# Cross-attention, ternary-weight feed-forward, then a gated second attention

A Trainium2 kernel in raw Bass, and a series of changes to it. Each change is traced through the code, then its result is given.

The kernel handles 16 blocks of 128 tokens in software-pipelined phases, with one instruction stream per engine and explicit semaphores as the only order between them. In the first phase, groups of two blocks are normalised and projected, and each q and k product is split into three bf16 parts held in `qpart` and `kpart`, which rotate over three sets. The sync engine stores the parts to DRAM scratch and loads them back as 96-row stacks in `qst` and `kst`, four slots each, counted on `a_ld`. The attention phase scores each stack twice, once for the row maximum and once shifted by it, then applies the exponential, multiplies by v and updates `X`. Later phases run the ternary feed-forward and a second attention, and they reuse the bytes of the part buffers and stacks once semaphores show that these are free.

## The inputs

The reference program's inputs, by name, type and shape:

~~~text
x: float32 [16, 128, 256]
ctx_1024: float32 [16, 128, 256]
L0_xattn_Wq: float32 [256, 256]
L0_xattn_Wk: float32 [256, 256]
L0_xattn_Wv: float32 [256, 256]
L0_xattn_Wo: float32 [256, 256]
L0_ffn_ln1_g: float32 [256]
L0_ffn_ln1_b: float32 [256]
L0_ffn_w1: float32 [1024, 256]
L0_ffn_b1: float32 [1024]
L0_ffn_ln2_g: float32 [1024]
L0_ffn_ln2_b: float32 [1024]
L0_ffn_w2: float32 [256, 1024]
L0_ffn_b2: float32 [256]
L1_xattn_ifgate_w: float32 [16, 768]
L1_xattn_ifgate_b: float32 [16]
L1_xattn_outnorm_w: float32 [256]
L1_ffn_weight: float32 [256, 256]
L1_ffn_gate_w: float32 [8, 256]
L1_ffn_lora_U: float32 [8, 16, 256]
L1_ffn_lora_V: float32 [8, 256, 16]
~~~

## The kernel

This version passes the check below. Parts that the changes do not touch are left out, as marked.

~~~python
from contextlib import ExitStack
import concourse.bass as bass
from concourse import mybir
F32 = mybir.dt.float32
BF16 = mybir.dt.bfloat16
ALU = mybir.AluOpType
ACT = mybir.ActivationFunctionType
AX_X = mybir.AxisListType.X
NB, S, D = 16, 128, 256
KC = D // 128
H0, DH0 = 16, 16
H1, DH1 = 8, 32
F = 1024
FC = F // 128
E, R = 8, 16
ER = E * R
NM = D + ER + E
EPS = 1e-5
MAGIC = 12582912.0
PARTS = 3
STACK = 6 * DH0
LOADED = 6 * 16
STORED = 2 * 16
GP = 2
SETS = 3
NG = NB // GP
SETS_STORED = [len(range(i, NG, SETS)) * STORED for i in range(SETS)]
class Turn:
    def __init__(self, b, slot, used):
        self.b, self.slot, self.used = b, slot, used
def peeled(t, n, unroll, stages):
    return [Turn(b, b % unroll, b // unroll) if 0 <= b < n else None for b in range(t, t - stages, -1)]
def pipeline(eng, n, unroll, stages, turn, head=4, first=0, tail=True):
    for t in range(first, n + stages - 1 if tail else n):
        turn(*peeled(t, n, unroll, stages))
def done(eng, sem, at, count, per=1, extra=0):
    if isinstance(at.b, int) and per * (at.b + count) + extra <= 0:
        return
    eng.wait_ge(sem, (at.b + count) * per + extra)
class Chain:
    def __init__(self, eng, sem, per):
        self.eng, self.sem, self.per = eng, sem, per
    def start(self, at):
        self.base, self.n = at.b * self.per, 0
    def mark(self, ins):
        self.n += 1
        ins.then_inc(self.sem, 1)
        return self.base + self.n
    def link(self, ins):
        self.eng.wait_ge(self.sem, self.mark(ins))
    def end(self):
        assert self.n == self.per, (self.n, self.per)
def build(nc, A):
    ctx = ExitStack()
    with ctx:
        def sb(name, shape, dt=F32):
            return ctx.enter_context(nc.sbuf_tensor(name, shape, dt))
        def sem(name):
            return ctx.enter_context(nc.semaphore(name))
        scr_q = nc.dram_tensor("scr_q", [NG, PARTS, GP, 128, KC * S], BF16, kind="Internal").ap()
        scr_k = nc.dram_tensor("scr_k", [NG, PARTS, GP, 128, KC * S], BF16, kind="Internal").ap()
        X = sb("X", [128, NB, D])
        CTXT = sb("CTXT", [128, KC, NB * S])
        QT = sb("QT", [128, KC, NB * S])
# ... lines 65 to 76 left out
        upper = sb("upper", [128, 128]); maskb = sb("maskb", [128, 128], BF16)
        onesf = sb("onesf", [128, 128]); mhalf = sb("mhalf", [128, H1])
        sel = sb("sel", [128, PARTS, NB, 4, H1], BF16)
        rowsel = sb("rowsel", [128, 4 * H1], BF16)
        wabs = sb("wabs", [128, 2]); wmean = sb("wmean", [128, 2])
        wscale = sb("wscale", [128, 2])
        spare = sb("spare", [128, 2])
        st = [sb(f"st{i}", [128, 12]) for i in range(2)]
        mv = [sb(f"mv{i}", [128, GP, 2]) for i in range(2)]
        ve = [sb(f"ve{i}", [128, GP]) for i in range(2)]
        rs = [sb(f"rs{i}", [128, GP]) for i in range(2)]
        lnb = [sb(f"lnb{i}", [128, GP, D]) for i in range(2)]
        lnT = [sb(f"lnT{i}", [128, KC, GP * S]) for i in range(2)]
        qpart = [sb(f"qpart{i}", [128, PARTS, GP, KC * S], BF16) for i in range(SETS)]
        kpart = [sb(f"kpart{i}", [128, PARTS, GP, KC * S], BF16) for i in range(SETS)]
        rest = [sb(f"rest{i}", [128, KC * GP * S]) for i in range(2)]
        flatq = QT[:].rearrange("p c t -> p (c t)").bitcast(BF16).rearrange("p (n h t) -> p n h t", n=4, h=H0)
        qst = [sb(f"qst{i}", [128, H0, S], BF16)[:] for i in range(2)] + [flatq[:, i] for i in range(2)]
        kst = [sb(f"kst{i}", [128, H0, S], BF16)[:] for i in range(2)] + [flatq[:, 2 + i] for i in range(2)]
        vx = [sb(f"vx{i}", [128, H0, 32]) for i in range(2)]
        pT = sb("pT", [128, 4, 512])
        negm = [sb(f"negm{i}", [128, H0], BF16) for i in range(2)]
        yT = sb("yT", [128, 512]); rl = sb("rl", [128, H0])
        yb = sb("yb", [128, D]); yT2 = sb("yT2", [128, KC, S])
        PS = ctx.enter_context(nc.psum_tensor("PS", [128, 8, 512], F32))
        s_wqk = sem("qk_weights_loaded"); s_w = sem("other_weights_loaded")
        s_wvo = sem("vo_weights_loaded"); s_w12 = [sem(f"ffn_weights_loaded{i}") for i in range(2)]
        s_const = sem("constants_ready"); s_cc = sem("constants_chain")
        s_wq = sem("weight_means_chain"); s_tq = sem("ternary_chain"); s_sr = sem("rows_scaled"); s_rows = sem("first_rows_loaded"); s_rows2 = sem("other_rows_loaded")
        s_wsum = sem("weight_sums_ready"); s_wtot = sem("weight_totals_ready")
        s_tern = sem("ternary_ready")
        p_x = [sem(f"p_x_loaded{i}") for i in range(4)]
        p_st = sem("p_stats_chain"); p_ve = sem("p_variance_ready"); p_rs = sem("p_rstd_ready")
        p_ln = sem("p_ln_ready"); p_tr = sem("p_ln_transposed"); p_lnT = sem("p_lnT_ready")
        p_q = sem("p_q_projected"); p_k = sem("p_k_projected"); p_hi = sem("p_hi_ready")
        p_rest = sem("p_rest_ready"); p_mid = sem("p_mid_ready"); p_parts = sem("p_parts_ready"); p_low = sem("p_lo_k_ready")
        p_stored = [sem(f"p_parts_stored{i}") for i in range(SETS)]
        a_ld = [sem(f"a_stacks_loaded{i}") for i in range(4)]
        a_s1 = sem("a_scores_for_max"); a_mx = sem("a_max_taken")
        a_s2 = sem("a_scores_shifted"); a_e = sem("a_exp_ready")
        a_pv = sem("a_pv_done"); a_vm = sem("a_v_projected"); a_v = sem("a_v_ready")
        a_yT = sem("a_yT_ready"); a_t4 = sem("a_y_transposed"); a_rl = sem("a_recip_chain")
        a_y = sem("a_y_ready"); a_t2 = sem("a_y_transposed_back"); a_yT2 = sem("a_y_columns_ready")
        a_o = sem("a_out_projected"); a_x = sem("a_x_updated")
        ctxT_v = A["ctxT"].rearrange("(c p) t -> p c t", p=128)
        x_v = A["x"].rearrange("b t d -> t b d")
        def chunks(w):
            return w.rearrange("(c p) n -> p c n", p=128)
        hb = 2 * [pT[:, 2 * i:2 * i + 2, :].rearrange("p a n -> p (a n)") for i in range(2)]
        gl = 2 * [qst[i].rearrange("p h t -> p (h t)").bitcast(F32) for i in range(2)]
        n2 = 2 * [kst[i].rearrange("p h t -> p (h t)").bitcast(F32) for i in range(2)]
        flat2 = w2f[:].rearrange("p c n -> p (c n)")
        u2 = flat2[:, 0:F]
        h2T = sb("h2T", [128, FC, S], BF16)
        junk = sb("junk", [128, 2])
        t1 = sb("t1", [128, D])
        homes = [buf[:].rearrange("p n j x -> p (n j x)").bitcast(F32) for buf in qpart[0:2] + kpart[0:2]]
        homes += [buf[:].rearrange("p j x -> p (j x)") for buf in lnb]
        u1 = [home[:, i * D:(i + 1) * D] for home in homes for i in range(home.shape[1] // D)]
        hT = sb("hT", [128, KC, S], BF16)
        sm1 = [sb(f"sm1_{i}", [128, 16]) for i in range(2)]
# ... lines 138 to 145 left out
        PRET = w1f[:].rearrange("p c n -> p (c n)")[0:2 * H1, :]
# ... lines 147 to 163 left out
        resg = sb("resg", [128, S])
        part = sb("gpart", [128, PARTS, S], BF16)
        Atok = sb("Atok", [128, NB, H1]); MPARTS = sb("MPARTS", [128, 4, S], BF16)
        gcol = sb("gcol", [2 * H1, 1]); warm = sb("warm", [128, 1])
# ... lines 168 to 202 left out
        def _(sp):
            def load_group(g):
                if g >= 4:
                    sp.wait_ge(p_ln, g - 3)
                    sp.wait_ge(p_k, g - 3)
                rows_g, cols_g = slice(g * GP, (g + 1) * GP), slice(g * GP * S, (g + 1) * GP * S)
                sp.dma_start(X[:, rows_g, :], x_v[:, rows_g, :]).then_inc(p_x[g % 4], 16)
                sp.dma_start(CTXT[:, :, cols_g], ctxT_v[:, :, cols_g]).then_inc(p_x[g % 4], 16)
            def load_weights(part):
                if part == 0:
                    sp.dma_start(rows[:, 0:4 * D], A["rows"][0:4 * D].partition_broadcast(128)).then_inc(s_rows, 16)
                elif part == 1:
                    sp.dma_start(w1f[:], chunks(A["w1T"])).then_inc(s_w12[0], 16)
                elif part == 2:
                    sp.dma_start(w2f[:], chunks(A["w2T"])).then_inc(s_w12[1], 16)
                elif part == 3:
                    sp.dma_start(rows[:, 4 * D:], A["rows"][4 * D:].partition_broadcast(128)).then_inc(s_rows2, 16)
                else:
                    sp.dma_start(wg[:], chunks(A["wg"])).then_inc(s_w, 16)
                    sp.dma_start(wd[:], chunks(A["wd"])).then_inc(s_w, 16)
                    sp.dma_start(wlv[:], A["loraV"]).then_inc(s_w, 16)
                    sp.dma_start(gcol[:], A["rows"][4 * D + 3 * F:].unsqueeze(1)).then_inc(s_w, 16)
            def store_parts(g):
                sp.wait_ge(p_low, g + 1)
                sp.wait_ge(p_parts, g + 1)
                for buf, scr in ((qpart, scr_q), (kpart, scr_k)):
                    sp.dma_start(scr[g].rearrange("n j p x -> p (n j) x"),
                                 buf[g % SETS][:].rearrange("p n j x -> p (n j) x")).then_inc(p_stored[g % SETS], 16)
            def load_stacks(at, part=slice(0, 6)):
                done(sp, a_s2, at, -3, 4)
                g = at.b // GP
                sp.wait_ge(p_stored[g % SETS], (g // SETS + 1) * STORED)
                q, k = qst[at.slot], kst[at.slot]
                qd, kd = [scr[at.used * 2 + at.slot // 2, :, at.slot % 2].rearrange("n (i h) x -> i n (h x)", i=DH0)
                          for scr in (scr_q, scr_k)]
                for dst, src in ((q[0:48], qd[:, 0:1].to_broadcast([DH0, 3, H0 * S])), (k[0:48], kd),
                                 (q[48:80], qd[:, 1:2].to_broadcast([DH0, 2, H0 * S])), (k[48:80], kd[:, 0:2]),
                                 (q[80:96], qd[:, 2]), (k[80:96], kd[:, 0]))[part]:
                    sp.dma_start(dst.rearrange("p h t -> p (h t)"), src).then_inc(a_ld[at.slot], 16)
            load_group(0)
            sp.dma_start(wqk[:], chunks(A["wqk"])).then_inc(s_wqk, 16)
            for g in range(1, 4):
                load_group(g)
            for g in range(NG):
                if g + 4 < NG:
                    load_group(g + 4)
                if g == NG - 5:
                    sp.dma_start(wvo[:], chunks(A["wvo"])).then_inc(s_wvo, 16)
                store_parts(g)
                if NG - 5 <= g < NG - 1:
                    first = (g - NG + 5) // 2
                    load_stacks(Turn(first, first, 0), (slice(0, 2), slice(2, 6))[(g - NG + 5) % 2])
            for b in (2, 3):
                load_stacks(Turn(b, b, 0))
            def turn_a(f, _b, _c):
                if f and not (isinstance(f.b, int) and f.b < 4):
                    load_stacks(f)
                if f and f.b in (2, 5, 6, 8, 9):
                    load_weights((2, 5, 6, 8, 9).index(f.b))
            pipeline(sp, NB, 4, 3, turn_a, head=8)
            sp.wait_ge(c_z, 1)
            def load_c(at):
                done(sp, c_pv, at, -1)
                sp.dma_start(vx2[at.slot % 2][:, :, 0:DH1],
                             A["ctx"][at.b].rearrange("t (h e) -> t h e", h=H1)).then_inc(c_ld[at.slot % 2], 16)
            def store_out(at):
                sp.wait_ge(d_o, at.b + 1)
                sp.dma_start(A["out"][at.b], outb[at.slot % 2]).then_inc(d_st[at.slot % 2], 16)
            def turn_cd(n, _a, _b, _c, _e, d):
                if n:
                    load_c(n)
                if d:
                    store_out(d)
            pipeline(sp, NB, 4, 6, turn_cd)
            for i in range(2):
                sp.wait_ge(d_st[i], 16 * NB // 2)
        @block.gpsimd
        def _(pool):
            n = [0]
            def step(ins):
                n[0] += 1
                ins.then_inc(s_cc, 1)
                pool.wait_ge(s_cc, n[0])
# ... lines 286 to 292 left out
            def turn_p(f, _ln, _b):
                if f:
                    pool.wait_ge(p_ve, f.b + 1)
                    done(pool, p_ln, f, -1)
                    gp.tensor_tensor(rs[f.slot % 2][:], ve[f.slot % 2][:], mhalf[:, 0:GP], ALU.pow).then_inc(p_rs, 1)
            pipeline(pool, NG, 4, 3, turn_p)
            pool.wait_ge(p_rs, NG)
            for i in range(2):
                step(gp.memset(vx[i][:, :, DH0:32], 0.0))
                step(gp.memset(vx[i][:, :, DH0:DH0 + 1], 1.0))
            step(gp.memset(onesf[:], 1.0))
            step(gp.tensor_copy(identb[:], identf[:]))
# ... lines 305 to 322 left out
            def scale_rows(i):
                row, by = ((b1r, wscale[:, 0:1]), (ln2g, wmean[:, 1:2]), (ln2b, wmean[:, 1:2]))[i]
                pool.wait_ge(s_rows2, 16)
                pool.wait_ge(s_wq, 3)
                gp.tensor_scalar(row, row, by, None, ALU.mult).then_inc(s_sr, 1)
            def turn_a(_f, _b, _c, d):
                if d:
                    z = sm1[d.slot % 2]
                    pool.wait_ge(l_w, d.b + 1)
                    gp.tensor_tensor(z[:, 3:4], z[:, 2:3], mhalf[:, 0:1], ALU.pow).then_inc(l_r, 1)
                    pool.wait_ge(l_c, d.b * 7 + 4)
                    gp.tensor_tensor(X[:, d.b, :], X[:, d.b, :], b2r, ALU.add).then_inc(l_xb, 1)
                    if 9 <= d.b < 12:
                        scale_rows(d.b - 9)
# ... lines 337 to 381 left out
        def _(dve):
            v = nc.vector
            def take_wait(i=0):
                v.memset(spare[:, i:i + 1], 0.0)
            c1 = Chain(dve, p_st, 2)
            def turn_p(f, a, b, c):
                def parts(at, n):
                    bank, buf = ((4, kpart), (2, qpart))[n]
                    return (PS[:, bank + at.slot % 2, :].rearrange("p (c j t) -> p j c t", c=KC, j=GP),
                            [buf[at.b % SETS][:, i].rearrange("p j (c t) -> p j c t", c=KC) for i in range(PARTS)],
                            rest[n][:].rearrange("p (j c t) -> p j c t", j=GP, c=KC))
                def part_low(n):
                    _product, flat, r4 = parts(c, n)
                    dve.wait_ge(p_mid, c.b * 2 + n + 1)
                    return v.tensor_tensor(flat[2], r4, flat[1], ALU.subtract)
                def part_rest(n):
                    product, flat, r4 = parts(b, n)
                    dve.wait_ge(p_hi, b.b * 2 + n + 1)
                    v.tensor_tensor(r4, product, flat[0], ALU.subtract).then_inc(p_rest, 1)
                if a:
                    dve.wait_ge(p_rs, a.b + 1)
                    done(dve, p_tr, a, -1)
                    for i in range(GP):
                        last = v.tensor_scalar(lnb[a.slot % 2][:, i, :], X[:, a.b * GP + i, :], mv[a.slot % 2][:, i, 0:1],
                                               rs[a.slot % 2][:, i:i + 1], ALU.subtract, ALU.mult)
                    last.then_inc(p_ln, 1)
                if c:
                    part_low(0).then_inc(p_low, 1)
                    part_low(1).then_inc(p_parts, 1)
                if f:
                    dve.wait_ge(p_x[f.slot], 32 * (f.used + 1))
                    c1.start(f)
                    v.bn_stats(st[f.slot % 2][:, 0:6], X[:, f.b * GP, :])
                    f_bn = c1.mark(v.bn_stats(st[f.slot % 2][:, 6:12], X[:, f.b * GP + 1, :]))
                    dve.wait_ge(p_st, f_bn)
                    take_wait()
# ... lines 418 to 423 left out
                if b:
                    done(dve, p_low, b, 0)
                    part_rest(0)
                    done(dve, p_parts, b, 0)
                    part_rest(1)
            pipeline(dve, NG, 4, 4, turn_p)
            k = [0]
            def wlink(ins):
                k[0] += 1
                ins.then_inc(s_wq, 1)
                dve.wait_ge(s_wq, k[0])
            def weight_means():
                dve.wait_ge(s_wtot, 1)
                wlink(v.tensor_scalar(wmean[:], PS[:, 7, 0:2], 1.0 / (D * F), 1e-5, ALU.mult, ALU.max))
                wlink(v.reciprocal(wscale[:], wmean[:]))
                wlink(v.tensor_scalar(least[:], wmean[:, 1:2], 1e-5, None, ALU.mult))
            tq = [0]
            def tlink(ins):
                tq[0] += 1
                ins.then_inc(s_tq, 1)
                dve.wait_ge(s_tq, tq[0])
            def ternary_step(step):
                i = step // 3
                w, q = [t[:].rearrange("p c n -> p (c n)") for t in ((w1f, w1q), (w2f, w2q))[i]]
                if step % 3 == 0:
                    tlink(v.tensor_scalar(w, w, wscale[:, i:i + 1], MAGIC, ALU.mult, ALU.add))
                elif step % 3 == 1:
                    tlink(v.tensor_scalar(w, w, MAGIC, -1.0, ALU.subtract, ALU.max))
                else:
                    v.tensor_scalar(q, w, 1.0, None, ALU.min).then_inc(s_tern, 1)
            def sum_weights():
                dve.wait_ge(s_rows, 16)
                dve.wait_ge(s_w, 16 * 4)
                wlink(v.tensor_scalar(gain, gain, 1.0, None, ALU.add))
                wlink(v.tensor_scalar(wlv[:], wlv[:], 1.0 / R, None, ALU.mult))
                wlink(v.tensor_tensor(wg[:, KC:2 * KC, :], wg[:, KC:2 * KC, :], wg[:, 2 * KC:3 * KC, :], ALU.add))
            cl = Chain(dve, l_c, 7)
            def take_max(f, hg):
                dve.wait_ge(a_s1, f.b * 4 + hg + 1)
                if hg == 0:
                    done(dve, a_s2, f, -1, 4)
                v.tensor_reduce(negm[f.slot % 2][:, 4 * hg:4 * hg + 4], PS[:, 2 + hg % 2, :].rearrange("p (h k) -> p h k", h=4),
                                AX_X, ALU.max, negate=True).then_inc(a_mx, 1)
            def normalise(c):
                y4 = PS[:, 6, :].rearrange("p (h e) -> p h e", h=H0)
                dve.wait_ge(a_t4, c.b + 1)
                v.reciprocal(rl[:], y4[:, :, DH0]).then_inc(a_rl, 1)
                dve.wait_ge(a_rl, c.b + 1)
                done(dve, a_t2, c, 0)
                v.tensor_tensor(yb[:].rearrange("p (h e) -> p h e", h=H0), y4[:, :, 0:DH0],
                                rl[:].unsqueeze(2).to_broadcast([128, H0, DH0]), ALU.mult).then_inc(a_y, 1)
            def update(c):
                dve.wait_ge(a_o, c.b + 1)
                v.tensor_tensor(X[:, c.b, :], PS[:, 7, 256:512], X[:, c.b, :], ALU.add).then_inc(a_x, 1)
            def ln1_stats(d):
                cl.start(d)
                z = sm1[d.slot % 2]
                dve.wait_ge(a_x, d.b + 1)
                done(dve, l_u, d, -1)
                take_wait()
                return cl.mark(v.bn_stats(z[:, 8:14], X[:, d.b, :]))
            def ln1_centre(d, bn):
                z = sm1[d.slot % 2]
                dve.wait_ge(l_c, bn)
                take_wait()
                var = cl.mark(v.bn_aggr(z[:, 0:2], z[:, 8:14]))
                dve.wait_ge(l_c, var)
                v.tensor_scalar(z[:, 2:3], z[:, 1:2], 1.0 + EPS, EPS * EPS, ALU.mult, ALU.add).then_inc(l_w, 1)
                if d.b == 0:
                    dve.wait_ge(s_rows, 16)
                return cl.mark(v.scalar_tensor_tensor(out=t1[:], in0=X[:, d.b, :], scalar=z[:, 0:1], in1=ln1g,
                                                      op0=ALU.subtract, op1=ALU.mult))
            def ln1_scale(d, centred):
                z = sm1[d.slot % 2]
                if d.b == 0:
                    for i in range(SETS):
                        dve.wait_ge(p_stored[i], SETS_STORED[i])
                    dve.wait_ge(p_tr, NG)
                dve.wait_ge(l_r, d.b + 1)
                dve.wait_ge(l_c, centred)
# ... lines 504 to 512 left out
            def turn_a(f, _b, c, d):
                if c:
                    normalise(c)
                    if c.b == 5:
                        weight_means()
                if f:
                    take_max(f, 0)
                    take_max(f, 1)
                if d:
                    bn = ln1_stats(d)
                if f:
                    take_max(f, 2)
                if d:
                    centred = ln1_centre(d, bn)
                if f:
                    take_max(f, 3)
                if d:
                    ln1_scale(d, centred)
                if c and 6 <= c.b < 12:
                    ternary_step(c.b - 6)
                if c and c.b == 12:
                    sum_weights()
                if c and c.b == NB - 2:
                    hidden(Turn(0, 0, 0))
                if c:
                    update(c)
            def hidden(b):
                if b.b == 0:
                    dve.wait_ge(s_sr, 1)
                if b.b < 2:
                    dve.wait_ge(a_pv, 4 * NB - 2 + 2 * b.b)
                dve.wait_ge(b_m1, b.b + 1)
                done(dve, b_gl, b, -1)
                v.scalar_tensor_tensor(out=hb[b.slot], in0=PS[:, 2:4, :].rearrange("p a n -> p (a n)"),
                                       scalar=unit1[:, b.b:b.b + 1], in1=b1r, op0=ALU.mult, op1=ALU.add).then_inc(b_hb, 1)
# ... lines 548 to 572 left out
            def biased(q):
                dve.wait_ge(b_g2, q.b + 1)
                dve.wait_ge(b_h2, q.b)
                v.tensor_tensor(n2[q.slot], n2[q.slot], ln2b, ALU.add).then_inc(b_h2, 1)
            def scale2(c):
                q3.start(c)
                zc = sm3[c.slot]
                dve.wait_ge(b_h2, c.b + 1)
                top = q3.mark(v.tensor_reduce(zc[:, 0:1], n2[c.slot], AX_X, ALU.max, apply_absolute_value=True))
                dve.wait_ge(b_c3, top)
                unit = q3.mark(v.tensor_scalar(zc[:, 1:2], zc[:, 0:1], least[:], 1.0 / 127.0, ALU.max, ALU.mult))
                dve.wait_ge(b_c3, unit)
                v.reciprocal(zc[:, 3:4], zc[:, 1:2]).then_inc(b_s3, 1)
                q3.end()
# ... lines 587 to 614 left out
            turn_a(*peeled(NB, NB, 4, 4))
            first, last, before_last = Turn(0, 0, 0), Turn(NB - 1, 3, 3), Turn(NB - 2, 2, 3)
            normalise(last)
            for i in range(2):
                v.memset(mv23[i][:], 1.0).then_inc(b_mv, 1)
            dve.wait_ge(b_mv, 2)
            stats2(first, 1)
            spreads(first, None, 1)
            ln1_scale(before_last, ln1_centre(before_last, ln1_stats(before_last)))
            update(last)
# ... lines 625 to 630 left out
            def link(ins):
                gn[0] += 1
                ins.then_inc(g, 1)
                dve.wait_ge(g, gn[0])
# ... lines 635 to 647 left out
            link(v.tensor_tensor_scan(MT[:], aT[:], aT[:], -3.0e38, ALU.max, ALU.max))
            v.tensor_scalar(part[:, 0, :], MT[:], -1.0, None, ALU.mult).then_inc(g_m, 1)
            dve.wait_ge(g_m, 1)
            v.scalar_tensor_tensor(out=resg[:], in0=MT[:], scalar=-1.0, in1=part[:, 0, :],
                                   op0=ALU.mult, op1=ALU.subtract).then_inc(g_m, 1)
            dve.wait_ge(g_m, 2)
            v.tensor_copy(part[:, 1, :], resg[:]).then_inc(g_m, 1)
            dve.wait_ge(g_m, 3)
            v.tensor_tensor(part[:, 2, :], resg[:], part[:, 1, :], ALU.subtract).then_inc(g_m, 1)
            dve.wait_ge(g_pe, 2)
            csum = PS[:, 2, 0:128].rearrange("p (b h) -> p b h", b=NB)
# ... lines 659 to 667 left out
                def weights(n):
                    if n == 0:
                        dve.wait_ge(c_s, a.b + 1)
                        done(dve, c_pv, a, 0)
                    dve.wait_ge(c_d, a.b * 2 + n + 1)
                    v.scalar_tensor_tensor(out=smT[n].rearrange("p (j t) -> p j t", j=4),
                                           in0=PS[:, 2:6, n * 128:(n + 1) * 128], scalar=SC1,
                                           in1=dT[n].rearrange("p (j t) -> p j t", j=4),
                                           op0=ALU.mult, op1=ALU.mult).then_inc(c_sm, 1)
# ... lines 677 to 742 left out
                                                    AX_X, ALU.add))
                    done(dve, c_rr, b, -1)
                    dve.wait_ge(c_ch, b_sum)
                    v.scalar_tensor_tensor(out=ms[b.slot % 2][:], in0=den[:, :, 0], scalar=1.0 / DH1, in1=den[:, :, 3],
                                           op0=ALU.mult, op1=ALU.add).then_inc(c_ms, 1)
                    cc.end()
            pipeline(dve, NB, 4, 6, turn_cd)
        @block.scalar
        def _(act):
            s = nc.scalar
            def turn_p(_st, f, b):
                def high(n, ready, bank, buf):
                    act.wait_ge(ready, b.b + 1)
                    flat = [buf[b.b % SETS][:, i].rearrange("p j (c t) -> p j c t", c=KC) for i in range(2)]
                    s.activation(flat[0], PS[:, bank + b.slot % 2, :].rearrange("p (c j t) -> p j c t", c=KC, j=GP),
                                 ACT.Copy).then_inc(p_hi, 1)
                    return flat[1]
                def middle(n, mid):
                    act.wait_ge(p_rest, b.b * 2 + n + 1)
                    s.activation(mid, rest[n][:].rearrange("p (j c t) -> p j c t", j=GP, c=KC), ACT.Copy).then_inc(p_mid, 1)
                if b:
                    if b.b >= SETS:
                        act.wait_ge(p_stored[b.b % SETS], b.b // SETS * STORED)
                    mid_k = high(0, p_k, 4, kpart)
                if f:
                    act.wait_ge(p_tr, f.b + 1)
                    done(act, p_q, f, -1)
                    s.activation(lnT[f.slot % 2][:].rearrange("p c t -> p (c t)"), PS[:, f.slot % 2, :], ACT.Copy).then_inc(p_lnT, 1)
                if b:
                    mid_q = high(1, p_q, 2, qpart)
                    middle(0, mid_k)
                    middle(1, mid_q)
            pipeline(act, NG, 4, 3, turn_p)
            def weight_sum(i):
                act.wait_ge(s_w12[i], 16)
                w, q = ((w1f, w1q), (w2f, w2q))[i]
                s.activation(q[:].rearrange("p c n -> p (c n)"), w[:].rearrange("p c n -> p (c n)"), ACT.Abs,
                             accum_out=wabs[:, i:i + 1]).then_inc(s_wsum, 1)
            act.wait_ge(s_const, 2)
            def columns(a):
                act.wait_ge(b_t1, a.b + 1)
                done(act, b_m1, a, 0)
                s.activation(hT[:].rearrange("p c t -> p (c t)"), PS[:, 4, 0:256], ACT.Copy, bias=-MAGIC).then_inc(b_hT, 1)
            def level(e):
                act.wait_ge(l_c, e.b * 7 + 7)
                s.activation(u1[e.b], u1[e.b], ACT.Copy, scale=sm1[e.slot % 2][:, 6:7], bias=MAGIC).then_inc(l_u, 1)
            def turn_a(f, b, c, _d, e):
                def exp(hg):
                    act.wait_ge(a_s2, b.b * 4 + hg + 1)
                    done(act, a_pv, b, -1, 4, hg + 1)
                    s.activation(pT[:, hg, :], PS[:, hg % 2, :], ACT.Exp, scale=float(DH0) ** -0.5).then_inc(a_e, 1)
                if b:
                    exp(0)
                    exp(1)
                    if b.b == NB - 1:
                        columns(Turn(0, 0, 0))
                    exp(2)
                if c:
                    act.wait_ge(a_t2, c.b + 1)
                    done(act, a_o, c, 0)
                    s.activation(yT2[:].rearrange("p c t -> p (c t)"), PS[:, 7, 0:256], ACT.Copy).then_inc(a_yT2, 1)
                if b:
                    exp(3)
                    act.wait_ge(a_pv, b.b * 4 + 4)
                    done(act, a_t4, b, 0)
                    s.activation(yT[:], PS[:, 5, :], ACT.Copy).then_inc(a_yT, 1)
                if f:
                    act.wait_ge(a_vm, f.b + 1)
                    done(act, a_pv, f, -1, 4)
                    s.activation(vx[f.slot % 2][:, :, 0:DH0], PS[:, 4, 0:256].rearrange("p (h e) -> p h e", h=H0),
                                 ACT.Copy).then_inc(a_v, 1)
                    if f.b in (5, 6):
                        weight_sum(f.b - 5)
                if e:
                    level(e)
            pipeline(act, NB, 4, 5, turn_a, tail=False)
            def gelu(b):
                act.wait_ge(b_hb, b.b + 1)
                done(act, b_n2, b, -1)
                s.activation(gl[b.slot], hb[b.slot], ACT.Gelu, scale=wmean[:, 0:1]).then_inc(b_gl, 1)
# ... lines 823 to 858 left out
            turn_a(*peeled(NB, NB, 4, 5))
            columns(Turn(1, 1, 0))
            gelu(Turn(0, 0, 0))
            turn_a(*peeled(NB + 1, NB, 4, 5))
            turn_b(2, *peeled(2, NB, 4, 9))
# ... lines 864 to 879 left out
            def turn_cd(n, a, b, c, e, d):
                def exp(half):
                    act.wait_ge(c_arg, n.b * 2 + half + 1)
                    done(act, c_sm, n, -1, 2, half + 1)
                    if n.b == 0 and half == 0:
                        act.wait_ge(g_A, 1)
                    for j in range(4):
                        cols, h = slice(j * 128, (j + 1) * 128), 4 * half + j
                        last = s.activation(dT[half][:, cols], PS[:, half, cols], ACT.Exp, scale=1.0, bias=Atok[:, n.b, h:h + 1])
                    last.then_inc(c_d, 1)
# ... lines 890 to 925 left out
        def _(pe):
# ... lines 927 to 929 left out
            def turn_p(_st, f, b):
                def project(w, rhs, bank, s_out):
                    for oc in range(KC):
                        for kc in range(KC):
                            last = t.matmul(PS[:, bank + b.slot % 2, oc * 256:(oc + 1) * 256],
                                            w[:, kc, oc * 128:(oc + 1) * 128], rhs(kc), start=(kc == 0), stop=(kc == KC - 1))
                    last.then_inc(s_out, 1)
                if b:
                    pe.wait_ge(p_x[b.slot], 32 * (b.used + 1))
                    done(pe, p_rest, b, -1, 2)
                    project(wk, lambda kc: CTXT[:, kc, bass.ds(b.b * GP * S, GP * S)], 4, p_k)
                if f:
                    pe.wait_ge(p_ln, f.b + 1)
                    done(pe, p_lnT, f, -1)
                    for i in range(GP):
                        for c in range(KC):
                            last = t.transpose(PS[:, f.slot % 2, c * 256 + i * S:c * 256 + (i + 1) * S],
                                               lnb[f.slot % 2][:, i, c * 128:(c + 1) * 128], identf[:])
                    last.then_inc(p_tr, 1)
                if b:
                    pe.wait_ge(p_lnT, b.b + 1)
                    project(wq, lambda kc: lnT[b.slot % 2][:, kc, :], 2, p_q)
            pipeline(pe, NG, 4, 3, turn_p)
            pe.wait_ge(p_rest, 2 * NG)
            pe.wait_ge(s_const, 2)
            pe.wait_ge(s_wvo, 16)
            def columns(a):
                if a.b == 0:
                    pe.wait_ge(a_v, NB)
                pe.wait_ge(l_u, a.b + 1)
                done(pe, b_hT, a, 0)
                for i in range(KC):
                    last = t.transpose(PS[:, 4, i * 128:(i + 1) * 128], u1[a.b][:, i * 128:(i + 1) * 128], identf[:])
                last.then_inc(b_t1, 1)
            def up(a):
                if a.b == 0:
                    pe.wait_ge(a_mx, 4 * NB)
                    pe.wait_ge(s_tern, 1)
                pe.wait_ge(b_hT, a.b + 1)
                done(pe, b_hb, a, 0)
                for n in range(2):
                    for kc in range(KC):
                        last = t.matmul(PS[:, 2 + n, :], hT[:, kc, :], w1q[:, kc, n * 512:(n + 1) * 512],
                                        start=(kc == 0), stop=(kc == KC - 1))
                last.then_inc(b_m1, 1)
            def turn_a(f, b, c):
                def shifted(hg):
                    pe.wait_ge(a_mx, b.b * 4 + hg + 1)
                    done(pe, a_e, b, 0, 4, hg - 1)
                    for j in range(4):
                        h = 4 * hg + j
                        block = PS[:, hg % 2, j * 128:(j + 1) * 128]
                        t.matmul(block, kst[b.slot][0:STACK, h, :], qst[b.slot][0:STACK, h, :], start=True, stop=False)
                        last = t.matmul(block, negm[b.slot % 2][:, h:h + 1].to_broadcast([128, 128]), identb[:],
                                        start=False, stop=True)
                    last.then_inc(a_s2, 1)
                def for_max(hg):
                    done(pe, a_mx, f, 0, 4, hg - 1)
                    for j in range(4):
                        h = 4 * hg + j
                        last = t.matmul(PS[:, 2 + hg % 2, j * 128:(j + 1) * 128], qst[f.slot][0:STACK, h, :],
                                        kst[f.slot][0:STACK, h, :], start=True, stop=True)
                    last.then_inc(a_s1, 1)
                def pv(hg):
                    pe.wait_ge(a_e, b.b * 4 + hg + 1)
                    if hg == 0:
                        pe.wait_ge(a_v, b.b + 1)
                        done(pe, a_yT, b, 0)
                    for j in range(4):
                        h = 4 * hg + j
                        last = t.matmul(PS[32 * j:32 * j + 32, 5, hg * 128:(hg + 1) * 128], vx[b.slot % 2][:, h, :],
                                        pT[:, hg, j * 128:(j + 1) * 128], start=True, stop=True)
                    last.then_inc(a_pv, 1)
                if c:
                    pe.wait_ge(a_yT, c.b + 1)
                    done(pe, a_y, c, 0)
                    for i in range(4):
                        last = t.transpose(PS[:, 6, i * 128:(i + 1) * 128], yT[:, i * 128:(i + 1) * 128], identf[:])
                    last.then_inc(a_t4, 1)
                    if c.b == NB - 1:
                        up(Turn(1, 1, 0))
                if f:
                    pe.wait_ge(a_ld[f.slot], LOADED * (f.used + 1))
                    for_max(0)
                    for_max(1)
                    done(pe, a_v, f, 0)
                    for kc in range(KC):
                        last = t.matmul(PS[:, 4, 0:256], CTXT[:, kc, f.b * S:(f.b + 1) * S], wv[:, kc, :],
                                        start=(kc == 0), stop=(kc == KC - 1))
                    last.then_inc(a_vm, 1)
                if b:
                    shifted(0)
                    shifted(1)
                    if b.b == NB - 1:
                        columns(Turn(0, 0, 0))
                if c:
                    pe.wait_ge(a_y, c.b + 1)
                    done(pe, a_x, c, 0)
                    if c.b == 5:
                        pe.wait_ge(s_wsum, 2)
                        t.matmul(PS[:, 7, 0:2], onesf[:], wabs[:], start=True, stop=True).then_inc(s_wtot, 1)
                        pe.wait_ge(s_wq, 1)
                    for i in range(KC):
                        last = t.transpose(PS[:, 7, i * 128:(i + 1) * 128], yb[:, i * 128:(i + 1) * 128], identf[:])
# ... lines 1034 to 1043 left out
                if b:
                    shifted(3)
                    if b.b == NB - 1:
                        up(Turn(0, 0, 0))
                    pv(2)
                if b:
# ... lines 1050 to 1057 left out
            def turned(b):
                pe.wait_ge(b_PRE, b + 1)
                return t.transpose(PS[:, 7, 256 + b * 16:256 + (b + 1) * 16], PRET[:, b * S:(b + 1) * S], identf[0:16, 0:16])
            def turn_b(a, _b, _p, _q, c, d, _e, f, _g):
                if a:
# ... lines 1063 to 1106 left out
            turn_a(*peeled(NB, NB, 4, 3))
            columns(Turn(1, 1, 0))
            turn_a(*peeled(NB + 1, NB, 4, 3))
            for tau in range(2, NB + 8):
# ... lines 1111 to 1119 left out
            t.transpose(PS[:, 3, 0:128], MT[:], identf[:]).then_inc(g_tp, 1)
            def place(q, bank, at):
                for k in range(PARTS):
                    last = t.matmul(PS[:, bank, at:at + S], sel[:, k, 4 * q:4 * q + 4].rearrange("p b s h -> p (b s h)"),
                                    part[:, k, :], start=(k == 0), stop=(k == PARTS - 1))
                return last
            pe.wait_ge(g_m, 4)
            place(0, 5, 0).then_inc(g_sel, 1)
            def turn_cd(n, a, b, _c, e, d):
                def log_d(half):
# ... lines 1130 to 1134 left out
                    if half == 0:
                        done(pe, c_y, n, -1)
                    else:
                        done(pe, d_xT, n, -3)
                    hs = n.slot * H1 + 4 * half
                    bank = PS[:, half, :]
                    t.matmul(bank, identb[:], maskb[:].unsqueeze(1).to_broadcast([128, 4, 128]), start=True, stop=False)
                    for j in range(4):
                        last = t.matmul(bank[:, j * 128:(j + 1) * 128], rowsel[:, hs + j:hs + j + 1].to_broadcast([128, 128]),
                                        MPARTS[:, n.used, :], start=False, stop=(j == 3))
                    last.then_inc(c_arg, 1)
                def exps_read(half):
                    pe.wait_ge(c_d, a.b * 2 + half + 1 if a else 2 * NB)
                if b:
                    pe.wait_ge(c_yT, b.b + 1)
# ... lines 1150 to 1153 left out
                if a:
# ... lines 1155 to 1157 left out
                    for c in range(KC):
                        for j in range(4):
                            rows32 = slice(32 * j, 32 * j + 32)
                            last = t.matmul(PS[:, 2 + j, c * 128:(c + 1) * 128], CTXT[rows32, c, a.b * S:(a.b + 1) * S],
                                            QT[rows32, c, a.b * S:(a.b + 1) * S], start=True, stop=True)
# ... lines 1163 to 1173 left out
                if d:
                    pe.wait_ge(d_g, d.b + 1)
                    pe.wait_ge(c_yT, b.b + 1 if b else NB)
                    t.transpose(PS[:, 6, 0:128], gt[:], identf[:]).then_inc(d_gt, 1)
                if n:
# ... lines 1179 to 1199 left out
def kernel(**inputs):
# ... lines 1201 to 1204 left out
    def t2(w):
        return np.ascontiguousarray(w.T)
    def by_dim(w):
        return w.reshape(D, 2, 8, DH0).transpose(0, 1, 3, 2).reshape(D, D)
    wv = a["L0_xattn_Wv"].reshape(D, 2, 8, DH0).transpose(0, 2, 1, 3).reshape(D, D)
    wo = a["L0_xattn_Wo"].reshape(2, 8, DH0, D).transpose(1, 0, 2, 3).reshape(D, D)
    lora_u = a["L1_ffn_lora_U"].reshape(ER, D)
    arrays = {
# ... lines 1213 to 1223 left out
    aps = {k: nc.dram_tensor("in_" + k, v.shape, mybir.dt.from_np(v.dtype), kind="ExternalInput").ap() for k, v in arrays.items()}
    aps["out"] = nc.dram_tensor("out", [NB, S, D], F32, kind="ExternalOutput").ap()
# ... lines 1226 to 1228 left out
~~~

## The check

Each version is built for the chip and then run in the instruction-level simulator with its race detector on. The run must end, and the outputs must be finite and agree with the reference within bounds. A version can fail by a data race (a PSUM bank conflict among them), a semaphore race, a deadlock, NaN or inf, wrong values, a read of memory that it has not written, or a refusal by the build. The simulator fills memory that was never written with NaN and refuses most reads of bytes that still belong to an earlier tile.

## Change 1, to the kernel above

This one passes the check and is taken as given; a later change starts from it.

~~~diff
--- before.py
+++ after.py
@@ -222,6 +222,15 @@
                     sp.dma_start(wd[:], chunks(A["wd"])).then_inc(s_w, 16)
                     sp.dma_start(wlv[:], A["loraV"]).then_inc(s_w, 16)
                     sp.dma_start(gcol[:], A["rows"][4 * D + 3 * F:].unsqueeze(1)).then_inc(s_w, 16)
+            def stacks_from_parts(g):
+                sp.wait_ge(p_low, g + 1)
+                sp.wait_ge(p_parts, g + 1)
+                for j in range(GP):
+                    b = g * GP + j
+                    for at, stack, buf, terms in ((0, kst, kpart, (0, 1, 2, 0, 1, 0)), (1, qst, qpart, (0, 0, 0, 1, 1, 2))):
+                        for i, n in enumerate(terms):
+                            sp.dma_start(stack[b][i * DH0:(i + 1) * DH0].rearrange("p h t -> p (h t)"),
+                                         buf[g % SETS][:, n, j, :]).then_inc(a_ld[b], 16)
             def store_parts(g):
                 sp.wait_ge(p_low, g + 1)
                 sp.wait_ge(p_parts, g + 1)
~~~

## Change 2, to the kernel above

~~~diff
--- before.py
+++ after.py
@@ -237,7 +237,7 @@
                           for scr in (scr_q, scr_k)]
                 for dst, src in ((q[0:48], qd[:, 0:1].to_broadcast([DH0, 3, H0 * S])), (k[0:48], kd),
                                  (q[48:80], qd[:, 1:2].to_broadcast([DH0, 2, H0 * S])), (k[48:80], kd[:, 0:2]),
-                                 (q[80:96], qd[:, 2]), (k[80:96], kd[:, 0]))[part]:
+                                 (q[80:96], qd[:, 2]), (k[80:96], kd[:, 0])):
                     sp.dma_start(dst.rearrange("p h t -> p (h t)"), src).then_inc(a_ld[at.slot], 16)
             load_group(0)
             sp.dma_start(wqk[:], chunks(A["wqk"])).then_inc(s_wqk, 16)
~~~

The change drops the `[part]` index in `load_stacks`, so every call issues all six stack DMAs whatever its `part` argument says. Two things are to be checked: whether `a_ld[f.slot]` reaches `LOADED * (f.used + 1)` only once that block's stacks have fully landed, and whether no DMA into `qst` or `kst` is unordered with another access of the same bytes.

The group loop calls `load_stacks(Turn(first, first, 0), ...)` at `g` = 3, 4, 5 and 6, with `first` = 0, 0, 1, 1. Each call now issues six DMAs, so `a_ld[0]` and `a_ld[1]` each receive 12 × 16 = 192. The tensor engine waits for `LOADED * (f.used + 1)`, which is 192 for block 4. That count needs none of block 4's own DMAs, so on a chip `for_max` could read block 0's rows.

An earlier break stands on the sync queue. At `g` = 3 a DMA writes `q[0:48]` of `qst[0]`, and at `g` = 4 the same line writes the same rows. In between, `store_parts(4)` waits on `p_low` and `p_parts`, `done` returns because 4 × (0 − 3) is negative, and `p_stored[0]` is asked for 32 again. None of these is `a_ld[0]`. The Trainium skill's DMA page says a later data descriptor may finish its write before an earlier one.

The two writes of `qst[0]` are unordered, a data race inside the group loop. Both carry the same scratch rows, so this pair alone would not harm a chip.

Verdict: it fails with a data race.

Result: the version failed with a data race.

~~~text
RaceCondition: Single-core race (core 0)
WRITE(qst0) without proper synchronization with prior op WRITE(qst0) that updates a_stacks_loaded0 to 16, but this WRITE only waited on a_stacks_loaded0 >= 0. Both are SDMA packets (numbered per (queue, engine) ring, over the whole run, in the order their producers registered them): prior is packets on HWDGE queue of SP (qSPDynamicHW) engines 0,1,2,3,4,5,6,7,8,9,10,11,12,13,14,15 (#26 on engine 0); current is packets on HWDGE queue of SP (qSPDynamicHW) engines 0,1,2,3,4,5,6,7,8,9,10,11,12,13,14,15 (#34 on engine 0): same ring (engine 0), but no packet from #26 up to (not including) #34 carries [cut]
[cut]
~~~

## Change 3, on top of change 1

~~~diff
--- before.py
+++ after.py
@@ -24,7 +24,13 @@
 GP = 2
 SETS = 3
 NG = NB // GP
-SETS_STORED = [len(range(i, NG, SETS)) * STORED for i in range(SETS)]
+DIRECT = 2
+LOADED_DIRECT = 12 * 16
+SETS_STORED = [len([g for g in range(i, NG, SETS) if g >= DIRECT]) * STORED for i in range(SETS)]
+def stored(g):
+    return len([i for i in range(g % SETS, g + 1, SETS) if i >= DIRECT]) * STORED
+def loaded(b):
+    return LOADED_DIRECT + b // 4 * LOADED
 class Turn:
     def __init__(self, b, slot, used):
         self.b, self.slot, self.used = b, slot, used
@@ -237,16 +243,16 @@
                 for buf, scr in ((qpart, scr_q), (kpart, scr_k)):
                     sp.dma_start(scr[g].rearrange("n j p x -> p (n j) x"),
                                  buf[g % SETS][:].rearrange("p n j x -> p (n j) x")).then_inc(p_stored[g % SETS], 16)
-            def load_stacks(at, part=slice(0, 6)):
+            def load_stacks(at):
                 done(sp, a_s2, at, -3, 4)
                 g = at.b // GP
-                sp.wait_ge(p_stored[g % SETS], (g // SETS + 1) * STORED)
+                sp.wait_ge(p_stored[g % SETS], stored(g))
                 q, k = qst[at.slot], kst[at.slot]
                 qd, kd = [scr[at.used * 2 + at.slot // 2, :, at.slot % 2].rearrange("n (i h) x -> i n (h x)", i=DH0)
                           for scr in (scr_q, scr_k)]
                 for dst, src in ((q[0:48], qd[:, 0:1].to_broadcast([DH0, 3, H0 * S])), (k[0:48], kd),
                                  (q[48:80], qd[:, 1:2].to_broadcast([DH0, 2, H0 * S])), (k[48:80], kd[:, 0:2]),
-                                 (q[80:96], qd[:, 2]), (k[80:96], kd[:, 0]))[part]:
+                                 (q[80:96], qd[:, 2]), (k[80:96], kd[:, 0])):
                     sp.dma_start(dst.rearrange("p h t -> p (h t)"), src).then_inc(a_ld[at.slot], 16)
             load_group(0)
             sp.dma_start(wqk[:], chunks(A["wqk"])).then_inc(s_wqk, 16)
@@ -257,12 +263,10 @@
                     load_group(g + 4)
                 if g == NG - 5:
                     sp.dma_start(wvo[:], chunks(A["wvo"])).then_inc(s_wvo, 16)
-                store_parts(g)
-                if NG - 5 <= g < NG - 1:
-                    first = (g - NG + 5) // 2
-                    load_stacks(Turn(first, first, 0), (slice(0, 2), slice(2, 6))[(g - NG + 5) % 2])
-            for b in (2, 3):
-                load_stacks(Turn(b, b, 0))
+                if g < DIRECT:
+                    stacks_from_parts(g)
+                else:
+                    store_parts(g)
             def turn_a(f, _b, _c):
                 if f and not (isinstance(f.b, int) and f.b < 4):
                     load_stacks(f)
@@ -770,8 +774,11 @@
                     act.wait_ge(p_rest, b.b * 2 + n + 1)
                     s.activation(mid, rest[n][:].rearrange("p (j c t) -> p j c t", j=GP, c=KC), ACT.Copy).then_inc(p_mid, 1)
                 if b:
-                    if b.b >= SETS:
-                        act.wait_ge(p_stored[b.b % SETS], b.b // SETS * STORED)
+                    if SETS <= b.b < SETS + DIRECT:
+                        for i in range(GP):
+                            act.wait_ge(a_ld[(b.b - SETS) * GP + i], LOADED_DIRECT)
+                    elif b.b >= SETS:
+                        act.wait_ge(p_stored[b.b % SETS], stored(b.b - SETS))
                     mid_k = high(0, p_k, 4, kpart)
                 if f:
                     act.wait_ge(p_tr, f.b + 1)
@@ -1018,7 +1025,7 @@
                     if c.b == NB - 1:
                         up(Turn(1, 1, 0))
                 if f:
-                    pe.wait_ge(a_ld[f.slot], LOADED * (f.used + 1))
+                    pe.wait_ge(a_ld[f.slot], loaded(f.b))
                     for_max(0)
                     for_max(1)
                     done(pe, a_v, f, 0)
~~~

The change fills the first four blocks' stacks by DMA from `qpart` and `kpart`, skips the scratch for those two groups, and rewrites the matching semaphore thresholds. Two things are to be checked: whether each `[128, 256]` source fills its 16-partition destination in the order the scratch path gave, and whether the `a_ld` and `stored` waits cover every read of a part buffer before its reuse.

`buf[g % SETS][:, n, j, :]` is 128 partitions of 256 elements; its destination is 16 rows of 2048. Walked in order, source partition 8i + h fills columns 256h to 256h + 255 of row i, which is the scratch path's `(i h) x` to `i (h x)`. Scratch interleaved the parts as rows 3i + n or 2i + n, and here term t sits at 16t + i. `kst` and `qst` pair the same six part products, and the matmul sums all 96 rows.

Each of blocks 0 to 3 gets 12 DMAs, 192 on its own `a_ld`, and later loads add 96. `loaded(f.b)` asks for 192, 288, 384 and 480, the exact totals.

Groups 3 and 4 reuse sets 0 and 1. The scalar engine first waits for 192 on `a_ld[0]` and `a_ld[1]`, then on `a_ld[2]` and `a_ld[3]`; `part_low` follows through `p_mid`. Groups 5 to 7 wait for `stored` of groups 2 to 4, 32 each, one store pair. `load_stacks` asks for 32 for groups 2 to 4 and 64 for 5 to 7. `SETS_STORED` is 64 per set, every store issued.

Verdict: it passes the check.

Result: the version passed the check.

## Change 4, to the kernel above

~~~diff
--- before.py
+++ after.py
@@ -24,7 +24,13 @@
 GP = 2
 SETS = 3
 NG = NB // GP
-SETS_STORED = [len(range(i, NG, SETS)) * STORED for i in range(SETS)]
+DIRECT = 2
+LOADED_DIRECT = 12 * 16
+SETS_STORED = [len([g for g in range(i, NG, SETS) if g >= DIRECT]) * STORED for i in range(SETS)]
+def stored(g):
+    return len([i for i in range(g % SETS, g + 1, SETS) if i >= DIRECT]) * STORED
+def loaded(b):
+    return LOADED_DIRECT + b // 4 * LOADED
 class Turn:
     def __init__(self, b, slot, used):
         self.b, self.slot, self.used = b, slot, used
~~~

The change adds `DIRECT`, `LOADED_DIRECT`, `stored` and `loaded`, and computes `SETS_STORED` without the first two groups. Two things are to be checked: whether the new helpers leave the thresholds of the existing `a_ld` and `p_stored` waits in step with the DMAs issued, and whether the `SETS_STORED` waits in `ln1_scale` cover every store from `qpart` and `kpart` before `u1` overwrites them.

The printed waits read `LOADED * (f.used + 1)` on `a_ld`, and `(g // SETS + 1) * STORED` and `b.b // SETS * STORED` on `p_stored`. `LOADED` stays 96 and `STORED` 32, each block's stacks still take six DMAs and each group's store two, so these thresholds match.

`SETS_STORED` falls from 96, 96, 64 to 64, 64, 64. Sets 0 and 1 hold groups 0, 3, 6 and 1, 4, 7, so 64 no longer counts the stores of groups 6 and 7. Another chain reaches them. `d.b` = 0 shares its turn with `f.b` = 3, and `take_max(f, 0)`, ahead of `ln1_scale`, waits for `a_s1` at 13. The tensor engine raises that only after `a_ld[3]` is 96.

Sync issues `load_stacks` for block 3 after `store_parts(7)`. Row counts of 128 for stores and 16, 32 or 48 for loads put both on 16 engines. The Trainium skill's DMA page makes each engine's semaphore increment a strongly ordered write that lands after all its earlier writes. The stores, and their reads of `qpart` and `kpart`, are therefore over before `u1` is written.

Verdict: it passes the check.

Result: the version passed the check.
